# A change to a kernel

A Trainium2 kernel in raw Bass. Each change is traced through the code before it is run; then its result is given, and at the end why.

## The inputs

From the reference program:

~~~python
kernel_name = 'mk_adj_resnorm_d4_adj_r2_aa1e63'
~~~

The reference program's inputs, by name, type and shape:

~~~text
x: float32 [2048, 256]
adj: float32 [2048, 2048]
L0_gnn_W: float32 [8, 256, 32]
L0_gnn_b: float32 [8, 32]
L1_gnn_W: float32 [256, 1024]
L1_gnn_a: float32 [4, 512, 1]
L2_gnn_W1: float32 [512, 256]
L2_gnn_b1: float32 [256]
L2_gnn_W2: float32 [512, 256]
L2_gnn_b2: float32 [256]
L3_gnn_W: float32 [256, 256]
~~~

## The kernel

This version passes the check below. Parts that the changes do not touch are left out, as marked.

~~~python
import math
from contextlib import ExitStack
import concourse.bass as bass
from concourse import mybir
def graph_stack(nc, x_in, adj_in, w0_in, b0_in, w1_in, a_in, w2a_in, b1_in, w2b_in, b2_in, w3_in, out):
    F32, F16, BF16 = mybir.dt.float32, mybir.dt.float16, mybir.dt.bfloat16
    ALU, ACT, AX = mybir.AluOpType, mybir.ActivationFunctionType, mybir.AxisListType
    P = 128
    N, D = x_in.shape
    T = N // P
    H, A2 = a_in.shape[0], a_in.shape[1]
    K2 = D // P
    KI = 2 * K2 * P
    R = 4
    CH = R * P
    PAIRS = (N // CH) * (H // 2)
    STEPS = PAIRS * T
    PW = D + 2
    WS = 64.0
    LCAP = 6 * math.log(2.0)
    SLOPE = 0.01
    EPS = 1e-5
    AHEAD = 3
    NL = 16
    LW = N // (NL // 2)
    JH = T // 2
    FIRST_LOADS = (0, 2, 1, 3)
    FIRST_CASTS = 6
    ctx = ExitStack()
    with ctx:
        def sb(name, shape, dt):
            return ctx.enter_context(nc.sbuf_tensor(name, shape, dt))
        def sem(name):
            return ctx.enter_context(nc.semaphore(name))
# ... lines 35 to 37 left out
        w0 = sb("w0", [P, 2, K2, D], F16)
# ... lines 39 to 53 left out
        total = sb("total", [P, R, D], F32)
# ... lines 55 to 73 left out
        ps = ctx.enter_context(nc.psum_tensor("ps", [P, 8, 512], F32))
        s_dram = nc.dram_tensor("s_scratch", [H, N], F32, kind="Internal").ap()
        def part(base, words, dt, text, **kw):
            v = base[:, words[0]:words[1]]
            if dt is not F32:
                v = v.bitcast(dt)
            return v.rearrange(text, **kw) if text else v
        PSET = T * 2 * PW // 2
# ... lines 82 to 84 left out
        STAGES = 4
        SW = JH * LW
# ... lines 87 to 91 left out
        VW = T * H * PW // 2
# ... lines 93 to 95 left out
        w0f = part(a_flat, (R * D, R * D + K2 * D), F32, "p (k f) -> p k f", k=K2)
        w3f = part(a_flat, (R * D + K2 * D, R * D + 2 * K2 * D), F32, "p (k f) -> p k f", k=K2)
        r_flat = rho[:, :, :, :].rearrange("p a b c -> p (a b c)")
        w2af = part(r_flat, (0, 4 * D), F32, "p (s k f) -> p k s f", s=2, k=K2)
        w2bf = part(r_flat, (4 * D, 8 * D), F32, "p (s k f) -> p k s f", s=2, k=K2)
        srow = r_flat[0:H, :]
        prod = ring_e[:, :, :].rearrange("p a (h f) -> p (a h) f", f=D)
        xt = ring_hl[:, :, :, :, :].rearrange("p a b c d -> p (a b c d)").rearrange("p (t c) -> p t c", t=T)
        tbank = [ps[:, 4 + b, 0:KI // 2].bitcast(F16) for b in range(2)]
        ld_x = [sem(f"ld_x{i}") for i in range(R)]
        ld_adj = [sem(f"ld_adj{i}") for i in range(STAGES)]
        ld_w0, ld_w3, ld_w1, ld_w2a, ld_w2b, ld_a, ld_b, ld_b12 = (sem(n) for n in (
            "ld_w0", "ld_w3", "ld_w1", "ld_w2a", "ld_w2b", "ld_a", "ld_b", "ld_b12"))
        s_cast, s_cast_act = sem("s_cast"), sem("s_cast_act")
        s_id0, s_id, s_one, s_nh = sem("s_id0"), sem("s_id"), sem("s_one"), sem("s_nh")
        s_wh, s_wl = sem("s_wh"), sem("s_wl")
        s_prod, s_wa, s_wah, s_was = sem("s_prod"), sem("s_wa"), sem("s_wah"), sem("s_was")
        s_xb = sem("s_xb")
# ... lines 114 to 129 left out
        s_z = sem("s_z")
        s_rd, s_ev = sem("s_rd"), sem("s_ev")
        s_out = sem("s_out")
        def tiles(eng, lo, hi, body):
            t = lo
            while t % R and t < hi:
                body(t, t % R)
                t += 1
            if hi - t > R:
                with eng.Fori(t // R, hi // R) as r:
                    for u in range(R):
                        body(r * R + u, u)
            else:
                for u in range(t, hi):
                    body(u, u % R)
        def pairs(eng, body, after):
            body(0, 0)
            with eng.Fori(0, PAIRS // 2 - 1) as c:
                body(c * 2 + 1, 1)
                body(c * 2 + 2, 0)
            body(PAIRS - 1, 1)
            after(PAIRS - 1)
        def cast_done(n):
            if n < FIRST_CASTS:
                return s_cast, 2 * ((FIRST_LOADS.index(n) if n < STAGES else n) + 1)
            return (s_cast, 2 * FIRST_CASTS + n - FIRST_CASTS + 2) if n % 2 == 0 else (s_cast_act, n - FIRST_CASTS + 1)
        def cast_of(n):
            src = stage[:, n % STAGES, :].rearrange("p (j w) -> p j w", j=JH)
            return adj[:, (n % 2) * JH:(n % 2 + 1) * JH, (n // 2) * LW:(n // 2 + 1) * LW], src
        at = bass.ds
        block = ctx.enter_context(nc.Block())
        @block.sync
        def _(sp):
            xr = x_in.rearrange("(t p) d -> p t d", p=P)
            for r in range(R):
                sp.dma_start(x[:, r * R:(r + 1) * R, :], xr[:, r * R:(r + 1) * R, :]).then_inc(ld_x[r], 16)
            sp.dma_start(bias0, b0_in.rearrange("(a n) -> a n", a=1).partition_broadcast(P)).then_inc(ld_b, 16)
            adj_n = adj_in.rearrange("c h p w -> (c h) p w")
            def load_adj(n):
                if n >= STAGES:
                    sp.wait_ge(*cast_done(n - STAGES))
                sp.dma_start(stage[:, n % STAGES, :], adj_n[n]).then_inc(ld_adj[n % STAGES], 16)
            for n in FIRST_LOADS:
                load_adj(n)
            sp.dma_start(w1f, w1_in.rearrange("(k p) (h f) -> p k h f", p=P, h=H)).then_inc(ld_w1, 16)
            sp.dma_start(abc.rearrange("p h s f -> p (h s f)"),
                         a_in.rearrange("h f a -> a (h f)").partition_broadcast(P)).then_inc(ld_a, 16)
            load_adj(STAGES)
            load_adj(STAGES + 1)
            sp.dma_start(part(r_flat, (0, 4 * D), F32, "p (c f) -> p c f", c=4),
                         w2a_in.rearrange("(c p) f -> p c f", p=P)).then_inc(ld_w2a, 16)
            sp.dma_start(part(r_flat, (4 * D, 8 * D), F32, "p (c f) -> p c f", c=4),
                         w2b_in.rearrange("(c p) f -> p c f", p=P)).then_inc(ld_w2b, 16)
            sp.dma_start(w3f, w3_in.rearrange("(k p) f -> p k f", p=P)).then_inc(ld_w3, 16)
            for n in range(STAGES + 2, NL):
                load_adj(n)
            sp.wait_ge(s_ph, 2 * T)
            sp.dma_start(s_dram, srow).then_inc(s_srow, 16)
            sp.wait_ge(s_srow, 16)
            def load_rho(chunk, b):
                for hh in range(2):
                    sp.dma_start(rho[:, b, hh, :], s_dram[2 * b + hh:2 * b + hh + 1, at(chunk * CH, CH)]
                                 .partition_broadcast(P)).then_inc(ld_rho[b], 16)
            load_rho(0, 0)
            load_rho(0, 1)
            with sp.Fori(1, N // CH) as c:
                for b in range(2):
                    sp.wait_ge(s_a, c * (2 * T) + (b - 1) * T)
                    load_rho(c, b)
            def store(t, u):
                sp.wait_ge(s_norm, t + (3 * T + 1))
                sp.dma_start(out.rearrange("(t p) d -> t p d", p=P)[at(t, 1)].rearrange("a p d -> p (a d)"),
                             x[:, at(t, 1), :].rearrange("p a d -> p (a d)")).then_inc(s_out, 16)
            tiles(sp, 0, T, store)
            sp.wait_ge(s_out, 16 * T)
        prep_w = {0: w0, 2: w2a, 3: w2b, 4: w3}
        def tile_of(buf, t):
            return buf[:, at(t, 1), :].rearrange("p a f -> p (a f)")
        @block.scalar
        def _(act):
            act.dma_start(w0f, w0_in.rearrange("(k p) h e -> p k (h e)", p=P)).then_inc(ld_w0, 16)
            act.wait_ge(ld_w0, 16)
            nc.scalar.activation(w0[:, 0, :, :], w0f, ACT.Copy, scale=WS).then_inc(s_wh, 1)
            def split_hi(k, t, u, src, ready):
                ready(act)
                if not (k == 0 and isinstance(t, int) and t < R):
                    act.wait_ge(s_t, t + (k * T - R + 1))
                nc.scalar.activation(xs[:, u, 0, :], tile_of(src, t), ACT.Copy).then_inc(s_hi, 1)
            def take_t(k, t, u):
                act.wait_ge(s_t, t + (k * T + 1))
                nc.scalar.activation(tile_of(xt, t), tbank[u % 2], ACT.Copy).then_inc(s_xt, 1)
            def take_p(k, t, u):
                act.wait_ge(s_w, t + (k * T + 1))
# ... lines 223 to 229 left out
                if k == 4:
                    nc.scalar.activation(tile_of(own, t), src, ACT.Copy, scale=disw[:, at(t, 1)])
                nc.scalar.activation(dst, src, ACT.Copy, scale=disw[:, at(t, 1)] if k == 4 else 1 / WS)\
                  .then_inc(s_ph, 1)
            def joint(k, src, ready, between={}):
                for t in range(AHEAD):
                    split_hi(k, t, t, src, lambda e: ready(e, t))
                for t in range(1 + AHEAD - 1, T + AHEAD + 1):
                    if t < T:
                        split_hi(k, t, t % R, src, lambda e: ready(e, t))
                    if t - AHEAD < T:
                        take_t(k, t - AHEAD, (t - AHEAD) % R)
                    if t - AHEAD > 0:
                        take_p(k, t - AHEAD - 1, (t - AHEAD - 1) % R)
                    if t - AHEAD in between:
                        between[t - AHEAD]()
            def lagged(k, first=0):
                def one(t, u):
                    take_t(k, t, u)
                    take_p(k, t, u)
                tiles(act, first, T, one)
            def w1_hi(kk):
                act.wait_ge(ld_w1, 16)
                ins = nc.scalar.activation(w1[:, 0, kk, :], w1ff[:, kk, :], ACT.Copy, scale=WS)
                if kk == K2 - 1:
                    ins.then_inc(s_wh, 1)
            joint(0, x, lambda e, t: e.wait_ge(ld_x[t // R], 16), {11: lambda: w1_hi(0), 12: lambda: w1_hi(1)})
            act.wait_ge(s_w, T)
            for n, bi in enumerate((b1_in, b2_in)):
                act.dma_start(b12[:, n, :], bi.rearrange("(a n) -> a n", a=1).partition_broadcast(P)).then_inc(ld_b12, 16)
            for buf, src, s in ((w2a, w2af, ld_w2a), (w2b, w2bf, ld_w2b)):
                act.wait_ge(s, 16)
                nc.scalar.activation(buf[:, 0, :, :].rearrange("p k (s f) -> p k s f", s=2), src, ACT.Copy, scale=WS)\
                  .then_inc(s_wh, 1)
            def cast_n(n):
                act.wait_ge(ld_adj[n % STAGES], (n // STAGES + 1) * 16)
                nc.scalar.activation(*cast_of(n), ACT.Copy).then_inc(s_cast_act, 2)
            act.wait_ge(ld_w3, 16)
            nc.scalar.activation(w3[:, 0, :, :], w3f, ACT.Copy, scale=WS).then_inc(s_wh, 1)
            act.wait_ge(s_wa, 4 * K2)
            nc.scalar.activation(was[:, 0], wa[:, :, :, :], ACT.Copy, scale=WS).then_inc(s_wah, 1)
            for t in range(R + 1):
                take_t(1, t, t % R)
                if t == 0:
                    act.wait_ge(s_wl, 3)
                take_p(1, t, t % R)
                cast_n(FIRST_CASTS + 1 + 2 * t)
# ... lines 277 to 284 left out
            def rho_exp(p, b):
                chunk16 = p // 2 if isinstance(p, int) else None
                act.wait_ge(ld_rho[b], 32 * (chunk16 + 1) if chunk16 is not None else (p + (2 - b)) * 16)
                if isinstance(p, int) and p < 2:
                    pass
                for hh in range(2):
                    h = 2 * b + hh
                    ins = nc.scalar.activation(rho[:, b, hh, :], rho[:, b, hh, :], ACT.Exp, scale=-(1 - SLOPE),
                                               bias=bias_g[:, h:h + 1])
                ins.then_inc(s_rx, 1)
            act.wait_ge(s_bw, 1)
            def value_hi(t, u):
                for half in range(2):
                    act.wait_ge(s_ht, t * 2 + (half + 1))
                    for hh in range(2):
                        h = 2 * half + hh
                        ins = nc.scalar.activation(
                            val[0][:, at(t, 1), h, 0:D].rearrange("p a f -> p (a f)"),
                            ps[:, 2 * u + half, hh * D:(hh + 1) * D], ACT.Copy, scale=betw[:, h, at(t, 1)])
                    ins.then_inc(s_yh, 1)
            tiles(act, 0, T - R, value_hi)
            rho_exp(0, 0)
            def exp_adj(p, q, jt):
                chunk = (p - q) // 2 if isinstance(p, int) else None
                n = p * T + jt
                if not isinstance(n, int) or n >= 2:
                    act.wait_ge(s_a, n - 1)
                col = chunk * CH if chunk is not None else (p - q) * (CH // 2)
                nc.scalar.activation(ring_e[:, jt % 2, :], adj[:, jt, at(col, CH)], ACT.Exp).then_inc(s_e, 1)
            def att_hi(p, jt):
                act.wait_ge(s_a, p * T + (jt + 1))
                if jt > 3:
                    act.wait_ge(s_mm, p * (T - 1) + (jt - 3))
                elif isinstance(p, int) and p == 0:
                    act.wait_ge(s_ht, 2 * R * (jt + 1))
                elif jt == 3:
                    act.wait_ge(s_z, p * (2 * R))
                else:
                    act.wait_ge(s_mm, p * (T - 1) + (jt - 2))
                nc.scalar.activation(ring_hl[:, jt % 4, 0], ring_a[:, jt % 2], ACT.Copy).then_inc(s_ah, 1)
            exp_adj(0, 0, 0)
            exp_adj(0, 0, 1)
            att_hi(0, 0)
            tiles(act, T - R, T, value_hi)
            def pair(p, q):
                for jt in range(T):
                    if isinstance(p, int) and p == 0 and jt < 2:
                        continue
                    exp_adj(p, q, jt)
                    if jt > 0:
                        att_hi(p, jt - 1)
                    elif not isinstance(p, int) or p > 0:
                        att_hi(p - 1, T - 1)
                    if jt == 8 and not (isinstance(p, int) and p == PAIRS - 1):
                        rho_exp(p + 1, 1 - q)
            pairs(act, pair, lambda p: att_hi(p, T - 1))
            act.wait_ge(s_al[0], STEPS // 2)
            act.wait_ge(s_al[1], STEPS // 2)
            joint(2, x, lambda e, t: e.wait_ge(s_norm, t + (T + 1)))
            lagged(3)
            lagged(4)
        @block.tensor
        def _(pe):
            def transpose(k, t, u):
                pe.wait_ge(s_lo, t + (k * T + 1))
                if not (isinstance(t, int) and k == 0 and t < 2):
                    pe.wait_ge(s_xt, t + (k * T - 1))
                for c in range(2 * K2):
                    ins = nc.tensor.transpose(tbank[u % 2][:, c * P:(c + 1) * P],
                                              xs[:, u, c // K2, (c % K2) * P:(c % K2 + 1) * P], ident[:, :])
                ins.then_inc(s_t, 1)
            TERMS = [(0, 0), (0, 1), (1, 0)]
            def project(k, t, u):
                pe.wait_ge(s_xt, t + (k * T + 1))
                if not (isinstance(t, int) and k == 0 and t < 2):
                    pe.wait_ge(s_c, t + (k * T - 1))
                if k == 2 and isinstance(t, int) and t < 2:
                    pe.wait_ge(s_ev, 2 * R * (PAIRS - 1) + 7 + t)
                xtt = tile_of(xt, t)
                bank = ps[:, 6 + u % 2, :]
                def xpart(a, kk):
                    return xtt[:, (a * K2 + kk) * P:(a * K2 + kk + 1) * P]
                steps = [(a, b, kk) for kk in range(K2) for a, b in TERMS]
                if k == 1:
                    for n, (a, b, kk) in enumerate(steps):
                        nc.tensor.matmul(bank[:, 0:H], xpart(a, kk), was[:, b, kk, 1, :],
                                         start=(n == 0), stop=(n == len(steps) - 1))
                    for n, (a, b, kk) in enumerate(steps):
                        ins = nc.tensor.matmul(bank[0:H, P:2 * P], was[:, b, kk, 0, :], xpart(a, kk),
                                               start=(n == 0), stop=(n == len(steps) - 1))
                    ins.then_inc(s_w, 1)
                    return
                w = prep_w[k]
                width = w.shape[3]
                for n, (a, b, kk) in enumerate(steps):
                    ins = nc.tensor.matmul(bank[:, 0:width], xpart(a, kk), w[:, b, kk, :],
                                           start=(n == 0), stop=(n == len(steps) - 1))
                ins.then_inc(s_w, 1)
            def agg_step(a, k, it, bank, j, done):
                width = D + 1 if a == 0 else D
                pp = pset[k % 2]
                lhs = adj[:, j, at(it * P, P)]
                nc.tensor.matmul(ps[:, bank, 0:width], lhs, pp[:, j, 0, 0:width], start=(j == 0), stop=False)
                ins = nc.tensor.matmul(ps[:, bank, 0:D], lhs, pp[:, j, 1, 0:D], start=False, stop=(j == T - 1))
                if done:
                    ins.then_inc(s_acc, 1)
            def group0(a, k, js):
                for j in js:
                    pe.wait_ge(s_c, k * T + j + 1)
                    for it in range(R):
                        if j == 0 and a > 0:
                            pe.wait_ge(s_sum, (a - 1) * T + T - R + it + 1)
                        agg_step(a, k, it, it, j, j == T - 1)
            def joint(k, a, per, ready=lambda j: None):
                transpose(k, 0, 0)
                j = 0
                for t in range(T):
                    if t + 1 < T:
                        transpose(k, t + 1, (t + 1) % R)
                    project(k, t, t % R)
                    while j < per * (t + 1 - T) + T - 1:
                        ready(j)
                        group0(a, k, [j])
                        j += 1
                group0(a, k, [T - 1])
            def rest(a, knext, ready):
                k = (0, 2, 3, 4)[a]
                def one(t, u):
                    ready(t, u)
                    pe.wait_ge(s_sum, t + (a * T - R + 1))
                    for j in range(T):
                        if j == 4 and knext is not None and not (isinstance(t, int) and t == R):
                            project(knext, t - R - 1, (u - 1) % R)
                        agg_step(a, k, t, u, j, j == T - 1)
                    if knext is not None:
                        transpose(knext, t - R, u)
                one(R, 0)
                tiles(pe, R + 1, T, one)
            def tail(k, a):
                e = T - R
                plan = [([0, 1, 2], e, e - 1), ([3, 4], e + 1, e), ([5, 6], e + 2, e + 1),
                        ([7, 8], e + 3, e + 2), ([9, 10], None, e + 3), (list(range(11, T)), None, None)]
                for js, tt, tp in plan:
                    group0(a, k, js)
                    if tt is not None:
                        transpose(k, tt, tt % R)
                    if tp is not None:
                        project(k, tp, tp % R)
            pe.wait_ge(s_id, 1)
            pe.wait_ge(s_wl, 1)
            def columns_cast(j):
                if j == 0:
                    pe.wait_ge(s_one, 1)
                if j % JH == 0:
                    pe.wait_ge(*cast_done(STAGES // 2 + j // JH))
            joint(0, 0, 2, columns_cast)
            def cast_ready(t, u):
                pe.wait_ge(s_cast, t + (FIRST_CASTS + 2 - u % 2))
                if not isinstance(t, int) or t >= FIRST_CASTS:
                    pe.wait_ge(s_cast_act, t + (2 - FIRST_CASTS - u % 2))
                if isinstance(t, int) and t == R + 1:
                    pe.wait_ge(s_was, 1)
            rest(0, 1, cast_ready)
            def values_half(t, u, half):
                xtt = tile_of(xt, t)
                if not (isinstance(t, int) and t < R):
                    pe.wait_ge(s_yl, t * 2 + (half + 1 - 2 * R))
                steps = [(a, b, kk) for kk in range(K2) for a, b in TERMS]
                for n, (a, b, kk) in enumerate(steps):
# ... lines 454 to 457 left out
            def values(t, u):
                for half in range(2):
                    values_half(t, u, half)
            pe.wait_ge(s_wl, 5)
            transpose(1, T - R, 0)
            project(1, T - R - 1, R - 1)
            for n in range(R):
                pe.wait_ge(s_sum, T - R + n + 1)
                values_half(n // 2, n // 2, n % 2)
                project(1, T - R + n, n)
                if n < R - 1:
                    transpose(1, T - R + n + 1, n + 1)
            pe.wait_ge(s_xt, 2 * T)
            values(2, 2)
            pe.wait_ge(s_c, 2 * T)
            values(3, 3)
            tiles(pe, R, T, values)
            pe.wait_ge(s_bl, 1)
            def pair(p, q):
                first = isinstance(p, int) and p == 0
                for jt in range(T):
                    pe.wait_ge(s_al[jt % 2], p * (T // 2) + (jt // 2 + 1))
                    for b in range(2 * R):
                        hh, it = b // R, b % R
                        if jt == 0 and first:
                            pe.wait_ge(s_yl, 2 * T - 2 * R + b + 1)
                        if jt == 0 and not first:
                            pe.wait_ge(s_ev, p * (2 * R) + (b + 1 - 2 * R))
                        h = 2 * q + hh
                        hi = ring_hl[:, jt % 4, 0, hh, it * P:(it + 1) * P]
                        lo = ring_hl[:, jt % 4, 1, hh, it * P:(it + 1) * P]
                        acc = ps[:, b, 0:D + 1]
                        nc.tensor.matmul(acc, hi, val[0][:, jt, h, 0:D + 1], start=(jt == 0), stop=False)
                        nc.tensor.matmul(acc, hi, val[1][:, jt, h, 0:D + 1], start=False, stop=False)
                        ins = nc.tensor.matmul(acc, lo, val[0][:, jt, h, 0:D + 1], start=False, stop=(jt == T - 1))
                        if jt == T - 1:
                            ins.then_inc(s_z, 1)
                    if jt < T - 1:
                        ins.then_inc(s_mm, 1)
            pairs(pe, pair, lambda p: None)
            pe.wait_ge(s_ev, 2 * R * (PAIRS - 1) + 6)
            joint(2, 1, T // R)
            rest(1, 3, lambda t, u: None)
            tail(3, 2)
            rest(2, 4, lambda t, u: None)
            tail(4, 3)
            rest(3, None, lambda t, u: None)
        @block.vector
        def _(dve):
            dve.wait_ge(s_wh, 1)
            nc.vector.scalar_tensor_tensor(w0[:, 1, :, :], w0f, WS, w0[:, 0, :, :], op0=ALU.mult, op1=ALU.subtract)\
              .then_inc(s_wl, 1)
            def cast_n(n):
                dve.wait_ge(ld_adj[n % STAGES], (n // STAGES + 1) * 16)
                nc.vector.tensor_copy(*cast_of(n)).then_inc(s_cast, 2)
            def split_lo(k, t, u, src):
                dve.wait_ge(s_hi, t + (k * T + 1))
                nc.vector.tensor_sub(xs[:, u, 1, :], tile_of(src, t), xs[:, u, 0, :]).then_inc(s_lo, 1)
            def take(k, t, u):
                dve.wait_ge(s_ph, t + (k * T + 1))
                b = ps[:, 6 + u % 2, :]
                if k == 1:
                    nc.vector.tensor_scalar(tile_of(dall, t), b[:, 0:H], 1 / WS, None, ALU.mult).then_inc(s_c, 1)
                    return
                hi = pset[k % 2][:, at(t, 1), 0, 0:D].rearrange("p a f -> p (a f)")
                lo = pset[k % 2][:, at(t, 1), 1, 0:D].rearrange("p a f -> p (a f)")
                ot = tile_of(own, t)
                if k in (2, 3):
                    nc.vector.scalar_tensor_tensor(ot, b[:, 0:D], 1 / WS, b12[:, k - 2, :],
                                                   op0=ALU.mult, op1=ALU.add)
                src = b[:, D:2 * D] if k in (2, 3) else b[:, 0:D]
                nc.vector.scalar_tensor_tensor(lo, src, disw[:, at(t, 1)] if k == 4 else 1 / WS, hi,
                                               op0=ALU.mult, op1=ALU.subtract).then_inc(s_c, 1)
            def hold(s, value):
                dve.wait_ge(s, value)
                nc.vector.memset(held[:, :], 0.0)
            def statistics(l, slot):
                nc.vector.bn_stats(stat[:, slot, :], total[:, slot, :]).then_inc(s_stat, 1)
                hold(s_stat, l + 1)
                nc.vector.bn_aggr(mv[:, slot, :], stat[:, slot, :]).then_inc(s_aggr, 1)
            def normalise(l, slot, xt_):
                dve.wait_ge(s_rstd, l + 1)
                nc.vector.tensor_scalar(xt_, total[:, slot, :], mv[:, slot, 0:1], rstd[:, slot:slot + 1],
                                        ALU.subtract, ALU.mult).then_inc(s_norm, 1)
            def stages(a, k, t, u):
                q, l = t + a * T, t + (a - 2) * T
                acc, xt_, ot, ht_, tot = ps[:, u, 0:D], tile_of(x, t), tile_of(own, t), tile_of(hid, t), total[:, u, :]
                def first():
                    if a == 0 and isinstance(t, int) and t == 0:
                        dve.wait_ge(s_xb, T)
                    dve.wait_ge(s_acc, q + 1)
                    if a == 0:
                        nc.vector.tensor_copy(deg[:, at(t, 1)], ps[:, u, D:D + 1]).then_inc(s_deg, 1)
                        nc.vector.tensor_tensor(tot, acc, xt_, ALU.add).then_inc(s_sum, 1)
                    else:
                        nc.vector.tensor_tensor(ht_ if a == 1 else ot, acc, ot, ALU.add).then_inc(s_sum, 1)
                def relu():
                    dve.wait_ge(s_sum, q + 1)
                    if a == 1:
                        nc.vector.tensor_scalar(ht_, ht_, 0.0, None, ALU.max).then_inc(s_h, 1)
                    elif a == 2:
                        nc.vector.scalar_tensor_tensor(ot, ot, 0.0, ht_, op0=ALU.max, op1=ALU.add).then_inc(s_u, 1)
                    else:
                        nc.vector.tensor_scalar(ot, ot, dis[:, at(t, 1)], 0.0, ALU.mult, ALU.max).then_inc(s_u, 1)
                def residual():
                    dve.wait_ge(s_u, l + 1)
                    if a == 2:
                        nc.vector.scalar_tensor_tensor(tot, ot, 0.0, xt_, op0=ALU.max, op1=ALU.add).then_inc(s_v, 1)
                    else:
                        nc.vector.tensor_tensor(tot, ot, xt_, ALU.add).then_inc(s_v, 1)
                def stats():
                    if a == 0:
                        dve.wait_ge(s_sum, q + 1)
                    else:
                        dve.wait_ge(s_v, l + 1)
                    nc.vector.bn_stats(stat[:, u, :], tot).then_inc(s_stat, 1)
                def aggregate_stats():
                    hold(s_stat, q + 1)
                    nc.vector.bn_aggr(mv[:, u, :], stat[:, u, :]).then_inc(s_aggr, 1)
# ... lines 577 to 584 left out
                def split():
                    dve.wait_ge(s_t, t + (k * T - R + 1))
                    if a == 1:
                        dve.wait_ge(s_h, t + 1)
                        nc.vector.tensor_scalar(xs[:, u, 0, :], ht_, 0.0, None, ALU.max).then_inc(s_hi, 1)
                    else:
                        nc.vector.tensor_scalar(xs[:, u, 0, :], tot, mv[:, u, 0:1], rstd[:, u:u + 1],
                                                ALU.subtract, ALU.mult).then_inc(s_hi, 1)
                if k is not None:
                    late_.append(split)
                return out_, late_
            def first_sums(a, k):
                lines = [sum(stages(a, k, t, t), []) for t in range(R)]
                for s, st in enumerate(lines[0]):
                    st()
                    if 0 < s < R:
                        lines[s][0]()
                for line in lines[len(lines[0]):]:
                    line[0]()
                rows = len(lines[0])
                for s in range(1, rows + 1):
                    for t in (1, 2):
                        if 1 <= s - (t - 1) < rows:
                            lines[t][s - (t - 1)]()
                for n, st in enumerate(lines[3][1:]):
                    if n + 1 == len(lines[3]) - len(stages(a, k, 3, 3)[1]) and k is not None:
                        take(k, 0, 0)
                    st()
            def other_sums(a, k, fill={}):
                def one(t, u):
                    early, late_ = stages(a, k, t, u)[0], stages(a, k, t - 1, (u - 1) % R)[1]
                    if isinstance(t, int) and t == R:
                        late_ = []
                    if k is not None and not (isinstance(t, int) and t == R and a > 0):
                        late_.append(lambda: take(k, t - R, u))
                    if isinstance(t, int) and t in fill:
                        late_.append(fill[t])
                    for n in range(max(len(early), len(late_))):
                        for st in early[n:n + 1] + late_[n:n + 1]:
                            st()
# ... lines 625 to 633 left out
            def sum_products(n):
                dve.wait_ge(s_prod, n + 1)
                heads = slice(2 * (n % 2), 2 * (n % 2) + 2)
                nc.vector.reduce_sum(wa[:, n // 4, n // 2 % 2, heads], prod[:, heads], axis=AX.X).then_inc(s_wa, 1)
            CAST, SUM = cast_n, sum_products
            between = {5: [(CAST, 0)], 8: [(CAST, 2)], 10: [(CAST, 1)], 12: [(CAST, 3), (SUM, 0)],
                       13: [(SUM, 1), (SUM, 2)], 14: [(SUM, 3), (CAST, 4), (SUM, 4)],
                       15: [(SUM, 5), (CAST, 5), (SUM, 6)], 16: [(SUM, 7)]}
            for t in range(T + AHEAD + 1):
                if t < T:
                    dve.wait_ge(ld_x[t // R], 16)
                    split_lo(0, t, t % R, x)
                if t > AHEAD:
                    take(0, t - AHEAD - 1, (t - AHEAD - 1) % R)
                for step, n in between.get(t - AHEAD, []):
                    step(n)
            def weight_lo(n, buf, src, halves=range(K2)):
                dve.wait_ge(s_wh, n + 1)
                for kk in halves:
                    hi, lo = buf[:, 0, kk, :], buf[:, 1, kk, :]
# ... lines 654 to 656 left out
                if kk == K2 - 1:
                    ins.then_inc(s_wl, 1)
            def was_lo():
                dve.wait_ge(s_wah, 1)
                nc.vector.scalar_tensor_tensor(was[:, 1], wa[:, :, :, :], WS, was[:, 0],
                                               op0=ALU.mult, op1=ALU.subtract).then_inc(s_was, 1)
            fill = {0: was_lo, 1: lambda: weight_lo(3, w2b, w2bf), 2: lambda: cast_n(8), 3: lambda: cast_n(10),
                    4: lambda: weight_lo(1, w1, w1ff), 5: lambda: cast_n(12), 6: lambda: cast_n(14),
# ... lines 665 to 680 left out
            dve.wait_ge(s_dmb, 1)
            nc.vector.tensor_scalar(bias_b[:, :], dmb[:, :], -SLOPE, None, ALU.mult).then_inc(s_bias, 1)
            nc.vector.tensor_scalar(bias_g[:, :], dmb[:, :], -(1 - SLOPE), LCAP, ALU.mult, ALU.add).then_inc(s_bias, 1)
            dve.wait_ge(s_gb, H)
            nc.vector.tensor_scalar(betw[:, :, :], bet[:, :, :], 1 / WS, None, ALU.mult).then_inc(s_bw, 1)
            nc.vector.tensor_scalar(bet4[:, :, :], bet[:, :, :], float(H), None, ALU.mult).then_inc(s_bw, 1)
            dve.wait_ge(s_bw, 2)
            def value_lo(t, u):
                for half in range(2):
                    dve.wait_ge(s_yh, t * 2 + (half + 1))
                    for hh in range(2):
                        h = 2 * half + hh
                        ins = nc.vector.scalar_tensor_tensor(
                            val[1][:, at(t, 1), h, 0:D].rearrange("p a f -> p (a f)"),
                            ps[:, 2 * u + half, hh * D:(hh + 1) * D], betw[:, h, at(t, 1)],
                            val[0][:, at(t, 1), h, 0:D].rearrange("p a f -> p (a f)"),
                            op0=ALU.mult, op1=ALU.subtract)
                    ins.then_inc(s_yl, 1)
            value_lo(0, 0)
            b4 = bet4[:, :, :].rearrange("p h t -> p t h")
            nc.vector.tensor_copy(val[0][:, :, :, D], b4).then_inc(s_bh, 1)
            dve.wait_ge(s_bh, 1)
            nc.vector.tensor_tensor(val[1][:, :, :, D], b4, val[0][:, :, :, D], ALU.subtract).then_inc(s_bl, 1)
            for t in range(1, R):
                value_lo(t, t)
            tiles(dve, R, T - R, value_lo)
            dve.wait_ge(s_gb, 2 * H)
            def cap_rho(p, b):
                dve.wait_ge(s_rx, p + 1)
                nc.vector.tensor_scalar(rho[:, b], rho[:, b], math.exp(LCAP), None, ALU.min).then_inc(s_rho, 1)
            cap_rho(0, 0)
            def weights(p, q, jt):
                n = p * T + jt
                if jt == 0:
                    dve.wait_ge(s_rho, p + 1)
                dve.wait_ge(s_e, n + 1)
                if not isinstance(n, int) or n >= 2:
                    dve.wait_ge(s_ah, n - 1)
                    dve.wait_ge(s_al[jt % 2], p * (T // 2) + jt // 2)
                for hh in range(2):
                    h = 2 * q + hh
                    ins = nc.vector.scalar_tensor_tensor(
                        ring_a[:, jt % 2, hh, :], rho[:, q, hh, :], gam[:, h, jt:jt + 1], ring_e[:, jt % 2, :],
                        op0=ALU.max, op1=ALU.mult)
                ins.then_inc(s_a, 1)
            def att_lo(m, jt):
                dve.wait_ge(s_ah, m + 1)
                nc.vector.tensor_sub(ring_hl[:, jt % 4, 1], ring_a[:, jt % 2], ring_hl[:, jt % 4, 0])\
                  .then_inc(s_al[0], 1)
            weights(0, 0, 0)
            weights(0, 0, 1)
            att_lo(0, 0)
            tiles(dve, T - R, T, value_lo)
            def take_attention(p, q):
                first = (p - q) * 2
                for b in range(2 * R + 1):
                    if b < 2 * R:
                        dve.wait_ge(s_z, p * (2 * R) + (b + 1))
                        nc.vector.reciprocal(rden[:, b:b + 1], ps[:, b, D:D + 1]).then_inc(s_rd, 1)
                    if b == 0:
                        continue
                    b -= 1
                    it = b % R
                    dve.wait_ge(s_rd, p * (2 * R) + (b + 1))
                    if b >= R:
                        dve.wait_ge(s_ev, p * (2 * R) + (it + 1))
                    xt_ = tile_of(x, first + it)
                    dst = total[:, it, :] if q == 1 and b >= R else xt_
                    nc.vector.scalar_tensor_tensor(dst, ps[:, b, 0:D], rden[:, b:b + 1], xt_,
                                                   op0=ALU.mult, op1=ALU.add).then_inc(s_ev, 1)
            def chunk_statistics(p):
                first = (p - 1) * 2
                dve.wait_ge(s_ev, p * (2 * R) + 2 * R)
                for it in range(R):
                    statistics(first + (T + it), it)
            def chunk_normalise(p):
                first = (p - 1) * 2
                for it in range(R):
                    normalise(first + (T + it), it, tile_of(x, first + it))
            def pair(p, q):
                first = isinstance(p, int) and p == 0
                for jt in range(T):
                    if not (first and jt < 2):
                        weights(p, q, jt)
                        if jt % 2 == 1:
                            att_lo(p * T + (jt - 1), jt - 1)
                    if not first:
                        if jt == 2:
                            take_attention(p - 1, 1 - q)
                        if q == 0 and jt == 5:
                            chunk_statistics(p - 1)
                        if q == 0 and jt == 8:
                            chunk_normalise(p - 1)
                    if jt == 12 and not (isinstance(p, int) and p == PAIRS - 1):
                        cap_rho(p + 1, 1 - q)
            def end(p):
                for t in range(AHEAD):
                    split_lo(2, t, t, x)
                take_attention(p, 1)
            pairs(dve, pair, end)
            dve.wait_ge(ld_b12, 32)
            for t in range(AHEAD, T + AHEAD + 1):
                if t < T:
                    split_lo(2, t, t % R, x)
                if t == AHEAD:
                    chunk_statistics(PAIRS - 1)
                if t == AHEAD + 1:
                    chunk_normalise(PAIRS - 1)
                if t > AHEAD:
                    take(2, t - AHEAD - 1, (t - AHEAD - 1) % R)
            first_sums(1, 3)
            other_sums(1, 3)
            first_sums(2, 4)
            other_sums(2, 4)
# ... lines 795 to 797 left out
        def _(pool):
# ... lines 799 to 807 left out
            def add_b0(t, u):
                pool.wait_ge(s_lo, t + 1)
                nc.gpsimd.tensor_tensor(tile_of(x, t), tile_of(x, t), bias0, ALU.add).then_inc(s_xb, 1)
# ... lines 811 to 819 left out
            def inv_std(l, slot):
                pool.wait_ge(s_aggr, l + 1)
                nc.gpsimd.tensor_tensor(veps[:, slot:slot + 1], mv[:, slot, 1:2], epsv[:, :], ALU.add).then_inc(s_ve, 1)
                pool.wait_ge(s_ve, l + 1)
                nc.gpsimd.tensor_tensor(rstd[:, slot:slot + 1], veps[:, slot:slot + 1], neghalf[:, 0:1], ALU.pow)\
                  .then_inc(s_rstd, 1)
            def prep_lo(k, t, u, src):
                pool.wait_ge(s_hi, t + (k * T + 1))
                nc.gpsimd.tensor_sub(xs[:, u, 1, :], tile_of(src, t), xs[:, u, 0, :]).then_inc(s_lo, 1)
            def norm_and_lo(t, u):
                inv_std(t, u)
                prep_lo(1, t, u, x)
            tiles(pool, 0, T, norm_and_lo)
            pool.wait_ge(s_dmx, 1)
            nc.gpsimd.partition_all_reduce(dmb[:, :], dmx[:, :], P, bass.bass_isa.ReduceOp.max).then_inc(s_dmb, 1)
            pool.wait_ge(s_deg, T)
            nc.gpsimd.tensor_scalar(degp[:, :], deg[:, :], 1.0, None, ALU.add).then_inc(s_degp, 1)
            pool.wait_ge(s_degp, 1)
            nc.gpsimd.tensor_tensor(dis[:, :], degp[:, :], neghalf[:, :], ALU.pow).then_inc(s_dis, 1)
            pool.wait_ge(s_dis, 1)
            nc.gpsimd.tensor_scalar(disw[:, :], dis[:, :], 1 / WS, None, ALU.mult).then_inc(s_disw, 1)
            def att_lo(m, jt):
                pool.wait_ge(s_ah, m + 1)
                nc.gpsimd.tensor_sub(ring_hl[:, jt % 4, 1], ring_a[:, jt % 2], ring_hl[:, jt % 4, 0])\
                  .then_inc(s_al[1], 1)
            def pair(p, q):
                first = isinstance(p, int) and p == 0
                for jt in range(1, T, 2):
                    att_lo(p * T + jt, jt)
                    if jt == 5 and q == 0 and not first:
                        for it in range(R):
                            inv_std((p - 2) * 2 + (T + it), it)
            pairs(pool, pair, lambda p: [inv_std((p - 1) * 2 + (T + it), it) for it in range(R)])
            tiles(pool, 0, T, lambda t, u: prep_lo(3, t, u, hid))
            def norm_and_last_lo(t, u):
                inv_std(t + 2 * T, u)
                prep_lo(4, t, u, x)
            tiles(pool, 0, T, norm_and_last_lo)
            tiles(pool, 3 * T, 4 * T, inv_std)
_ORDER = ["x", "adj", "L0_gnn_W", "L0_gnn_b", "L1_gnn_W", "L1_gnn_a", "L2_gnn_W1", "L2_gnn_b1", "L2_gnn_W2",
          "L2_gnn_b2", "L3_gnn_W"]
def kernel(**inputs):
# ... lines 862 to 875 left out
    for k in _ORDER:
        a = np.ascontiguousarray(host[k])
        arrays[f"in_{k}"] = a
        args.append(nc.dram_tensor(f"in_{k}", a.shape, _mybir.dt.from_np(a.dtype), kind="ExternalInput").ap())
    args.append(nc.dram_tensor("out_x", host["x"].shape, _mybir.dt.float32, kind="ExternalOutput").ap())
# ... lines 881 to 884 left out
~~~

## The check

Each version is built for the chip and then run in the instruction-level simulator with its race detector on. The run must end, and the outputs must be finite and agree with the reference within bounds. A version can fail by a data race, a semaphore race, a deadlock, NaN or inf, wrong values, a read of memory that it has not written, or a refusal by the build. The simulator fills memory that was never written with NaN and refuses most reads of bytes that still belong to an earlier tile.

## Change 1, to the kernel above

~~~diff
--- before.py
+++ after.py
@@ -149,6 +149,8 @@
                 body(c * 2 + 2, 0)
             body(PAIRS - 1, 1)
             after(PAIRS - 1)
+        def x_loaded(t):
+            return ld_x[t // R], 32 if 0 < t < R else 16
         def cast_done(n):
             if n < FIRST_CASTS:
                 return s_cast, 2 * ((FIRST_LOADS.index(n) if n < STAGES else n) + 1)
@@ -161,8 +163,10 @@
         @block.sync
         def _(sp):
             xr = x_in.rearrange("(t p) d -> p t d", p=P)
+            sp.dma_start(x[:, 0, :], xr[:, 0, :]).then_inc(ld_x[0], 16)
             for r in range(R):
-                sp.dma_start(x[:, r * R:(r + 1) * R, :], xr[:, r * R:(r + 1) * R, :]).then_inc(ld_x[r], 16)
+                first = max(r * R, 1)
+                sp.dma_start(x[:, first:(r + 1) * R, :], xr[:, first:(r + 1) * R, :]).then_inc(ld_x[r], 16)
             sp.dma_start(bias0, b0_in.rearrange("(a n) -> a n", a=1).partition_broadcast(P)).then_inc(ld_b, 16)
             adj_n = adj_in.rearrange("c h p w -> (c h) p w")
             def load_adj(n):
@@ -202,14 +206,16 @@
                              x[:, at(t, 1), :].rearrange("p a d -> p (a d)")).then_inc(s_out, 16)
             tiles(sp, 0, T, store)
             sp.wait_ge(s_out, 16 * T)
+        LAST_BANKS = [*range(R, 2 * R), *range(R)]
         prep_w = {0: w0, 2: w2a, 3: w2b, 4: w3}
         def tile_of(buf, t):
             return buf[:, at(t, 1), :].rearrange("p a f -> p (a f)")
         @block.scalar
         def _(act):
             act.dma_start(w0f, w0_in.rearrange("(k p) h e -> p k (h e)", p=P)).then_inc(ld_w0, 16)
-            act.wait_ge(ld_w0, 16)
-            nc.scalar.activation(w0[:, 0, :, :], w0f, ACT.Copy, scale=WS).then_inc(s_wh, 1)
+            def w0_hi():
+                act.wait_ge(ld_w0, 16)
+                nc.scalar.activation(w0[:, 0, :, :], w0f, ACT.Copy, scale=WS).then_inc(s_wh, 1)
             def split_hi(k, t, u, src, ready):
                 ready(act)
                 if not (k == 0 and isinstance(t, int) and t < R):
@@ -234,6 +240,8 @@
             def joint(k, src, ready, between={}):
                 for t in range(AHEAD):
                     split_hi(k, t, t, src, lambda e: ready(e, t))
+                    if k == 0 and t == 0:
+                        w0_hi()
                 for t in range(1 + AHEAD - 1, T + AHEAD + 1):
                     if t < T:
                         split_hi(k, t, t % R, src, lambda e: ready(e, t))
@@ -253,7 +261,7 @@
                 ins = nc.scalar.activation(w1[:, 0, kk, :], w1ff[:, kk, :], ACT.Copy, scale=WS)
                 if kk == K2 - 1:
                     ins.then_inc(s_wh, 1)
-            joint(0, x, lambda e, t: e.wait_ge(ld_x[t // R], 16), {11: lambda: w1_hi(0), 12: lambda: w1_hi(1)})
+            joint(0, x, lambda e, t: e.wait_ge(*x_loaded(t)), {11: lambda: w1_hi(0), 12: lambda: w1_hi(1)})
             act.wait_ge(s_w, T)
             for n, bi in enumerate((b1_in, b2_in)):
                 act.dma_start(b12[:, n, :], bi.rearrange("(a n) -> a n", a=1).partition_broadcast(P)).then_inc(ld_b12, 16)
@@ -302,7 +310,7 @@
                             val[0][:, at(t, 1), h, 0:D].rearrange("p a f -> p (a f)"),
                             ps[:, 2 * u + half, hh * D:(hh + 1) * D], ACT.Copy, scale=betw[:, h, at(t, 1)])
                     ins.then_inc(s_yh, 1)
-            tiles(act, 0, T - R, value_hi)
+            tiles(act, 0, T - 2 * R, value_hi)
             rho_exp(0, 0)
             def exp_adj(p, q, jt):
                 chunk = (p - q) // 2 if isinstance(p, int) else None
@@ -325,15 +333,16 @@
             exp_adj(0, 0, 0)
             exp_adj(0, 0, 1)
             att_hi(0, 0)
-            tiles(act, T - R, T, value_hi)
+            att_hi(0, 1)
+            tiles(act, T - 2 * R, T, value_hi)
             def pair(p, q):
                 for jt in range(T):
                     if isinstance(p, int) and p == 0 and jt < 2:
                         continue
                     exp_adj(p, q, jt)
-                    if jt > 0:
+                    if jt > 0 and not (isinstance(p, int) and p == 0 and jt == 2):
                         att_hi(p, jt - 1)
-                    elif not isinstance(p, int) or p > 0:
+                    elif jt == 0:
                         att_hi(p - 1, T - 1)
                     if jt == 8 and not (isinstance(p, int) and p == PAIRS - 1):
                         rho_exp(p + 1, 1 - q)
@@ -355,11 +364,13 @@
                 ins.then_inc(s_t, 1)
             TERMS = [(0, 0), (0, 1), (1, 0)]
             def project(k, t, u):
+                if k == 0 and isinstance(t, int) and t == 0:
+                    pe.wait_ge(s_wl, 1)
                 pe.wait_ge(s_xt, t + (k * T + 1))
                 if not (isinstance(t, int) and k == 0 and t < 2):
                     pe.wait_ge(s_c, t + (k * T - 1))
                 if k == 2 and isinstance(t, int) and t < 2:
-                    pe.wait_ge(s_ev, 2 * R * (PAIRS - 1) + 7 + t)
+                    pe.wait_ge(s_ev, 2 * R * (PAIRS - 1) + 3 + t)
                 xtt = tile_of(xt, t)
                 bank = ps[:, 6 + u % 2, :]
                 def xpart(a, kk):
@@ -412,17 +423,20 @@
                 def one(t, u):
                     ready(t, u)
                     pe.wait_ge(s_sum, t + (a * T - R + 1))
+                    prep = knext is not None and not (isinstance(t, int) and t == R)
                     for j in range(T):
-                        if j == 4 and knext is not None and not (isinstance(t, int) and t == R):
+                        if j == 1 and prep and knext != 1:
+                            transpose(knext, t - R - 1, (u - 1) % R)
+                        if j == (4 if knext == 1 else 6) and prep:
                             project(knext, t - R - 1, (u - 1) % R)
                         agg_step(a, k, t, u, j, j == T - 1)
-                    if knext is not None:
+                    if knext == 1:
                         transpose(knext, t - R, u)
                 one(R, 0)
                 tiles(pe, R + 1, T, one)
             def tail(k, a):
                 e = T - R
-                plan = [([0, 1, 2], e, e - 1), ([3, 4], e + 1, e), ([5, 6], e + 2, e + 1),
+                plan = [([0], e - 1, None), ([1, 2], e, e - 1), ([3, 4], e + 1, e), ([5, 6], e + 2, e + 1),
                         ([7, 8], e + 3, e + 2), ([9, 10], None, e + 3), (list(range(11, T)), None, None)]
                 for js, tt, tp in plan:
                     group0(a, k, js)
@@ -431,7 +445,6 @@
                     if tp is not None:
                         project(k, tp, tp % R)
             pe.wait_ge(s_id, 1)
-            pe.wait_ge(s_wl, 1)
             def columns_cast(j):
                 if j == 0:
                     pe.wait_ge(s_one, 1)
@@ -478,6 +491,8 @@
                 for jt in range(T):
                     pe.wait_ge(s_al[jt % 2], p * (T // 2) + (jt // 2 + 1))
                     for b in range(2 * R):
+                        if isinstance(p, int) and p == PAIRS - 1 and jt == T - 1:
+                            b = LAST_BANKS[b]
                         hh, it = b // R, b % R
                         if jt == 0 and first:
                             pe.wait_ge(s_yl, 2 * T - 2 * R + b + 1)
@@ -495,8 +510,11 @@
                     if jt < T - 1:
                         ins.then_inc(s_mm, 1)
             pairs(pe, pair, lambda p: None)
-            pe.wait_ge(s_ev, 2 * R * (PAIRS - 1) + 6)
-            joint(2, 1, T // R)
+            pe.wait_ge(s_ev, 2 * R * (PAIRS - 1) + 2)
+            def attention_read(j):
+                if j == 0:
+                    pe.wait_ge(s_ev, 2 * R * PAIRS)
+            joint(2, 1, T // R, attention_read)
             rest(1, 3, lambda t, u: None)
             tail(3, 2)
             rest(2, 4, lambda t, u: None)
@@ -504,9 +522,6 @@
             rest(3, None, lambda t, u: None)
         @block.vector
         def _(dve):
-            dve.wait_ge(s_wh, 1)
-            nc.vector.scalar_tensor_tensor(w0[:, 1, :, :], w0f, WS, w0[:, 0, :, :], op0=ALU.mult, op1=ALU.subtract)\
-              .then_inc(s_wl, 1)
             def cast_n(n):
                 dve.wait_ge(ld_adj[n % STAGES], (n // STAGES + 1) * 16)
                 nc.vector.tensor_copy(*cast_of(n)).then_inc(s_cast, 2)
@@ -641,8 +656,12 @@
                        15: [(SUM, 5), (CAST, 5), (SUM, 6)], 16: [(SUM, 7)]}
             for t in range(T + AHEAD + 1):
                 if t < T:
-                    dve.wait_ge(ld_x[t // R], 16)
+                    dve.wait_ge(*x_loaded(t))
                     split_lo(0, t, t % R, x)
+                if t == 0:
+                    dve.wait_ge(s_wh, 1)
+                    nc.vector.scalar_tensor_tensor(w0[:, 1, :, :], w0f, WS, w0[:, 0, :, :],
+                                                   op0=ALU.mult, op1=ALU.subtract).then_inc(s_wl, 1)
                 if t > AHEAD:
                     take(0, t - AHEAD - 1, (t - AHEAD - 1) % R)
                 for step, n in between.get(t - AHEAD, []):
@@ -703,7 +722,7 @@
             nc.vector.tensor_tensor(val[1][:, :, :, D], b4, val[0][:, :, :, D], ALU.subtract).then_inc(s_bl, 1)
             for t in range(1, R):
                 value_lo(t, t)
-            tiles(dve, R, T - R, value_lo)
+            tiles(dve, R, T - 2 * R, value_lo)
             dve.wait_ge(s_gb, 2 * H)
             def cap_rho(p, b):
                 dve.wait_ge(s_rx, p + 1)
@@ -730,32 +749,32 @@
             weights(0, 0, 0)
             weights(0, 0, 1)
             att_lo(0, 0)
-            tiles(dve, T - R, T, value_lo)
-            def take_attention(p, q):
+            tiles(dve, T - 2 * R, T, value_lo)
+            def take_attention(p, q, banks=range(2 * R)):
                 first = (p - q) * 2
-                for b in range(2 * R + 1):
-                    if b < 2 * R:
-                        dve.wait_ge(s_z, p * (2 * R) + (b + 1))
+                for n in range(2 * R + 1):
+                    if n < 2 * R:
+                        b = banks[n]
+                        dve.wait_ge(s_z, p * (2 * R) + (n + 1))
                         nc.vector.reciprocal(rden[:, b:b + 1], ps[:, b, D:D + 1]).then_inc(s_rd, 1)
-                    if b == 0:
+                    if n == 0:
                         continue
-                    b -= 1
-                    it = b % R
-                    dve.wait_ge(s_rd, p * (2 * R) + (b + 1))
-                    if b >= R:
+                    b, it = banks[n - 1], banks[n - 1] % R
+                    dve.wait_ge(s_rd, p * (2 * R) + n)
+                    if n > R:
                         dve.wait_ge(s_ev, p * (2 * R) + (it + 1))
                     xt_ = tile_of(x, first + it)
-                    dst = total[:, it, :] if q == 1 and b >= R else xt_
+                    dst = total[:, it, :] if q == 1 and n > R else xt_
                     nc.vector.scalar_tensor_tensor(dst, ps[:, b, 0:D], rden[:, b:b + 1], xt_,
                                                    op0=ALU.mult, op1=ALU.add).then_inc(s_ev, 1)
-            def chunk_statistics(p):
+            def chunk_statistics(p, its=range(R)):
                 first = (p - 1) * 2
-                dve.wait_ge(s_ev, p * (2 * R) + 2 * R)
-                for it in range(R):
+                for it in its:
+                    dve.wait_ge(s_ev, p * (2 * R) + R + it + 1)
                     statistics(first + (T + it), it)
-            def chunk_normalise(p):
+            def chunk_normalise(p, its=range(R)):
                 first = (p - 1) * 2
-                for it in range(R):
+                for it in its:
                     normalise(first + (T + it), it, tile_of(x, first + it))
             def pair(p, q):
                 first = isinstance(p, int) and p == 0
@@ -776,16 +795,17 @@
             def end(p):
                 for t in range(AHEAD):
                     split_lo(2, t, t, x)
-                take_attention(p, 1)
+                take_attention(p, 1, LAST_BANKS)
             pairs(dve, pair, end)
+            NORMS_AT = T - R - 5
             dve.wait_ge(ld_b12, 32)
             for t in range(AHEAD, T + AHEAD + 1):
                 if t < T:
                     split_lo(2, t, t % R, x)
-                if t == AHEAD:
-                    chunk_statistics(PAIRS - 1)
-                if t == AHEAD + 1:
-                    chunk_normalise(PAIRS - 1)
+                if 0 <= t - NORMS_AT < R:
+                    chunk_statistics(PAIRS - 1, [t - NORMS_AT])
+                if 0 < t - NORMS_AT <= R:
+                    chunk_normalise(PAIRS - 1, [t - NORMS_AT - 1])
                 if t > AHEAD:
                     take(2, t - AHEAD - 1, (t - AHEAD - 1) % R)
             first_sums(1, 3)
~~~

### Trace

1. Hunks in order.
 - `x_loaded`: wait value 32 on `ld_x[0]` for t 1..3, otherwise 16.
 - SP: tile 0 of `x` gets its own DMA, and both DMAs increment `ld_x[0]`.
 - `LAST_BANKS` = 4,5,6,7,0,1,2,3.
 - ACT: `w0_hi` follows `split_hi(0, 0)`; `value_hi` splits at T-2R; `att_hi(0, 1)` moves ahead of the second part.
 - PE: the `s_wl` wait moves into `project`; `s_ev` thresholds drop by 4; `rest`/`tail` move transposes for k 3 and 4; the last pair's last step uses `LAST_BANKS`; `attention_read` is added.
 - DVE: w0 low part follows `split_lo(0)`; `value_lo` splits at T-2R; `take_attention` takes `banks`; `chunk_statistics`/`chunk_normalise` go per tile at `NORMS_AT`.

2. Sizes. `xt` views `ring_hl` as T tiles, and LCAP and LW fit T=16, R=4, D=256, H=4, N=2048, so PAIRS=8 and `NORMS_AT` = 7.

3. Load of x. SP issues `x[:, 0, :]` with `.then_inc(ld_x[0], 16)` and at once `x[:, 1:4, :]` with `.then_inc(ld_x[0], 16)`. No wait lies between them. ACT before `split_hi(0,0)` and DVE before `split_lo(0,0)` wait `ld_x[0] >= 16`. Is 16 reachable only by the first DMA? The Trainium skill on DMA says that each of up to 16 engines posts its own +1, that completion is not FIFO per issuing queue, and that two DMAs in flight on one semaphore can meet a wait for 16 before the first has landed. With 15 engines of DMA one done and one engine of DMA two done, the value is 16 and some partitions of tile 0 are missing. Both waits at t=0 are ambiguous. The waits of 32 for t 1..3 are sound. `ld_x[1..3]` have one DMA each.

4. Does other code close it? ACT is the first reader, and `s_hi` comes after its own ambiguous wait. DVE has the same value 16. Nothing on SP separates the DMAs. Other semaphores carrying two loads (`ld_rho[b]` at 32 per chunk, `ld_b12` at 32) are waited at the full sum, and `load_adj` reuses a stage semaphore only after `cast_done`. The finding stands.

5. w0. `w0_hi` makes `s_wh` 1, DVE waits 1 and makes `s_wl` 1, and PE waits 1 inside `project(0,0)`. The earlier `transpose(0,0)` needs only `ident`, `xs` and `s_lo` 1, which DVE posts before its `s_wh` wait. No cycle; w0 is first read after `s_wl`.

6. Value split. ACT runs `value_hi` 0..7, then `att_hi(0,0)` needs `s_ht` 8 and `att_hi(0,1)` needs `s_ht` 16 and `s_a` 2. PE `values(7)` half 1 waits `s_yl` 8, reached by `value_lo(3)`. DVE does tiles 0..7, `weights` 0 and 1, giving `s_a` 2. `ring_hl` slot 1 overlies `xt` tiles 4..7, which PE has read by `s_ht` 16. Then tiles 8..15 go as `Fori(2,4)`. In `pair` at p=0, jt=2 skips the repeated `att_hi(0,1)` and jt=3 issues `att_hi(0,2)`, so `s_ah` keeps its order. For p>0 at jt=0, `att_hi(p-1, 15)` is still issued.

7. Last pair. PE finishes banks 4,5,6,7,0..3, raising `s_z` to 57..64. DVE position n waits `56+n+1`, so counts match. `s_rd` wait n matches position. For n>R, the wait `s_ev >= 56+it+1` matches the first write of tile it, since 4..7 map to it 0..3. PE transposes into banks 4 and 5 after `s_ev` 58, `project` into 6 and 7 after 59 and 60. Each equals that bank's read. Banks 0..3 are written by `group0` only after `s_ev` 64 at j=0. ACT's `xt` writes over `ring_hl` follow `s_t`, and the Trainium skill states that matmuls complete in program order, so the attention matmuls are finished.

8. Statistics. Tile it waits `s_ev >= p*8+4+it+1`, the write of `total[it]`. In the final loop, statistics run at t=7..10 and normalise at t=8..11. ACT `split_hi(2,12)` needs `s_norm` 29; DVE gives l=12+16=28, hence 29, at t=8. DVE at t=8 needs `take(2,4)`, which needs ACT iteration 8, ahead of ACT's stop at 12. No cycle. Pool's final `inv_std` calls follow in the same l order.

9. `rest` for k 3 and 4. Iteration t=5 transposes tile 0 at j=1 and projects it at j=6; t=15 handles tile 10. `tail` starts with transpose 11, then transpose 12 with project 11, so each tile appears once. Does `split` starve? Split of tile t-1 in DVE iteration t needs transpose of t-5, done in PE iteration t at j=1. DVE's `take(k,0,0)` in `first_sums` waits on PE iteration 5, whose needs include `s_sum` of tiles 0 and 1 and `s_lo` of tile 0. `group0([0])` in `tail` needs `s_sum` of tile 15, an early stage of iteration 15, before `take` 11. Parts of `other_sums`, `stages` and `take_p` are left out; the printed lines show no cycle. `rest(0, 1)` keeps its old placement because `knext == 1`; with `knext` None nothing is issued.

10. Weighing. The reordered banks, sums and transposes close on their counts. What remains is `ld_x[0] >= 16` with two unordered DMAs incrementing the same semaphore, at the first read in the kernel. That is a wait different increments can meet, so a semaphore race is expected first. The stale read of tile 0 would be its consequence. The doubt is whether the detector treats DMAs of one queue as ordered; the stated chip behaviour does not.

Verdict before the run: it fails with a semaphore race (chance of passing: 17 in 100).

### Result

The version failed with a semaphore race.

~~~text
SemaphoreRace: Activation (I-207) waits for semaphore $100 ld_x0 >= 16, which can be met by SP (I-52) (incremented it to 16) and also by SP (I-53) (incremented it to 32): on hardware the wait may pass after either.
~~~

## Trying a fix

Step 3 found it: I-207 is the Activation wait for `ld_x0 >= 16`; I-52 and I-53 are the two SP loads that raise `ld_x[0]` to 16 and 32. Tile 0 needs its own semaphore, which keeps the early load without making SP wait.

~~~diff
--- before.py
+++ after.py
@@ -112,4 +112,5 @@
         s_prod, s_wa, s_wah, s_was = sem("s_prod"), sem("s_wa"), sem("s_wah"), sem("s_was")
         s_xb = sem("s_xb")
+        ld_x_first = sem("ld_x_first")
         s_hi, s_lo = sem("s_hi"), sem("s_lo")
         s_t, s_xt = sem("s_t"), sem("s_xt")
@@ -151,5 +152,5 @@
             after(PAIRS - 1)
         def x_loaded(t):
-            return ld_x[t // R], 32 if 0 < t < R else 16
+            return (ld_x_first if t == 0 else ld_x[t // R]), 16
         def cast_done(n):
             if n < FIRST_CASTS:
@@ -164,5 +165,5 @@
         def _(sp):
             xr = x_in.rearrange("(t p) d -> p t d", p=P)
-            sp.dma_start(x[:, 0, :], xr[:, 0, :]).then_inc(ld_x[0], 16)
+            sp.dma_start(x[:, 0, :], xr[:, 0, :]).then_inc(ld_x_first, 16)
             for r in range(R):
                 first = max(r * R, 1)
~~~

Each load of `x` now has one semaphore and reaches exactly 16. ACT and DVE both use `x_loaded`, so tile 0 waits on its own load and tiles 1 to 3 on `ld_x[0]`. One semaphore is added. The main doubt is a second fault, hidden until now by this early stop, in the reordered banks, value tiles or transposes, or in a left-out line that depended on the old order; the printed counts close. Chance of passing: 80 in 100.

The patched version passed the check.

The run bears out the cause: with `ld_x_first` for tile 0, the race is gone and the check passes; the patched version was not run on a chip. The patch cures the fault on both ACT and DVE, since both call `x_loaded`. SP gains no wait, and apart from tile 0's semaphore the change stays as it was. The price is one more semaphore. The second fault that the forecast allowed for did not show.

## Why change 1 failed

When two DMAs in flight increment one semaphore, a wait for less than their full sum proves neither load complete. The Trainium skill on DMA gives the ground: each participating engine posts its own +1, and DMAs on one queue need not complete in order. A chip could then read stale partitions of tile 0. Before the change each `ld_x[r]` received one DMA, so 16 was its full count.

The trace in hindsight. The forecast before the first run was right, for the real cause. Step 3 decided it, and step 4 found nothing that closes it. Step 8 errs where it says "DVE at t=8 needs `take(2,4)`" before reaching `s_norm` 29. At t = 8 `chunk_normalise` stands ahead of `take`, so the last take before it is `take(2, 3)`, fed by ACT iteration 7. `split_lo(2, 8)`, also ahead of it, needs `split_hi(2, 8)` of ACT iteration 8, which is still ahead of ACT's stop at 12, so the no-cycle finding survives. Step 5 is too broad where it says that `w0` is first read after `s_wl`: DVE reads `w0[:, 0, :, :]` after `s_wh` to make the low part, and only PE's reads come after `s_wl`. Step 7 is inexact where it says that each threshold equals its bank's read: bank 4 is read by `s_ev` 57, and the transpose into it waits for 58, which is later and safe. Step 2's sizes were partly a guess, and `LCAP`, which is `6 * math.log(2.0)`, does not bear on them. Step 9 leaned on partly omitted `other_sums`, `stages` and `take_p`. The result settles step 10's doubt: the checker does not treat the increments of these two DMAs of one queue as ordered. The patched version keeps the reordered banks, sums and transposes and passed.

To carry over. When one load is split into two DMAs so that its first part can be used early, check that the early wait is on a semaphore the second DMA does not increment, unless the second DMA's increments are ordered after that early wait or after the first DMA's full count.
